# A change to a kernel

A Trainium2 kernel in raw Bass. Each change is traced through the code before it is run; then its result is given, and at the end why.

## The inputs

From the reference program:

~~~python
kernel_name = 'mk_conv_seq_d1_conv_nchw256_r4_8e952e'
~~~

The reference program's inputs, by name, type and shape:

~~~text
x: float32 [32, 64, 16, 16]
L0_conv_dw0_w: float32 [64, 1, 3, 3]
L0_conv_dw0_s: float32 [64]
L0_conv_dw0_b: float32 [64]
L0_conv_f0_w1: float32 [128, 64, 1, 1]
L0_conv_f0_s1: float32 [128]
L0_conv_f0_b1: float32 [128]
L0_conv_f0_w2: float32 [64, 128, 1, 1]
L0_conv_f0_s2: float32 [64]
L0_conv_f0_b2: float32 [64]
L0_conv_wq: float32 [64, 64]
L0_conv_wkv: float32 [128, 64]
L0_conv_pos: float32 [1, 49, 64]
L0_conv_scale_p: float32 [1, 1, 64]
L0_conv_dwc_w: float32 [16, 1, 5, 5]
L0_conv_dwc_b: float32 [16]
L0_conv_proj_w: float32 [64, 64]
L0_conv_proj_b: float32 [64]
L0_conv_dw1_w: float32 [64, 1, 3, 3]
L0_conv_dw1_s: float32 [64]
L0_conv_dw1_b: float32 [64]
L0_conv_f1_w1: float32 [128, 64, 1, 1]
L0_conv_f1_s1: float32 [128]
L0_conv_f1_b1: float32 [128]
L0_conv_f1_w2: float32 [64, 128, 1, 1]
L0_conv_f1_s2: float32 [64]
L0_conv_f1_b2: float32 [64]
~~~

## The kernel

This version passes the check below. Parts that the changes do not touch are left out, as marked.

~~~python
from contextlib import ExitStack
import numpy as np
import concourse.bass as bass
from concourse import mybir
F32 = mybir.dt.float32
BF16 = mybir.dt.bfloat16
ALU = mybir.AluOpType
ACT = mybir.ActivationFunctionType
AX_X = mybir.AxisListType.X
B, C, HW, HID = 32, 64, 16, 128
NH, HD, WR = 4, 16, 7
PX = HW * HW
NG = 8
GP = 2
GC = GP * PX
# ... lines 16 to 28 stand in the diff
def columns(table):
    at, out = 0, {}
# ... lines 31 to 36 left out
def shape_constants():
    c = np.zeros((128, CTOT), np.float32)
    def put(name):
# ... lines 40 to 45 stand in the diff
    n_band = tok // HW * WR + tok % HW - WR * wx
    pair, low = tok // 64, tok % 64
    bot_ok = low >= 32
    n_bot = (low // HW - 2) * WR + tok % HW - WR * wx
    same = wx[:, None] == wx[None]
# ... lines 51 to 68 left out
    for dy in range(5):
        for dx in range(5):
# ... lines 71 to 75 left out
    for y in range(WR):
        for dx in range(5):
            for x_out in range(HW):
                x_in = x_out + dx - 2
# ... lines 80 to 82 left out
class Count:
    def __init__(self, sem):
        self.sem, self.n = sem, 0
    def mark(self, ins):
        ins.then_inc(self.sem, 1)
# ... lines 88 to 101 stand in the diff
            return ctx.enter_context(nc.sbuf_tensor(name, list(shape), dt))
        def sem(name):
            return ctx.enter_context(nc.semaphore(name))
        ps = ctx.enter_context(nc.psum_tensor("ps", [128, 8 * 512], F32))
        def bank(k, n=1):
            return ps[:, 512 * k:512 * (k + n)]
        P_DW, P_H, P_QK, P_V = 0, 1, 3, 6
        cst = sb("cst", 128, CTOT)
        wts = sb("wts", 128, WTOT)
        def cc(name, p=128):
            a, b = CCOL[name]
            return cst[0:p, a:b]
        def ww(name, p=128):
# ... lines 115 to 128 stand in the diff
        wqk = sb("wqk_bd", 128, 4, C)
        wv = sb("wv_bd", 128, 2, C)
        projt = sb("projt", 128, 2, C)
        projc = sb("projc", 128, 1)
# ... lines 133 to 141 left out
        padr = sb("padr", 96, C)
# ... lines 143 to 153 left out
        vband = sb("vband", 128, NG, 8, C)
        vbot = sb("vbot", 128, NG, 2, C)
# ... lines 156 to 162 stand in the diff
        y = sb("y", 128, NG, GC)
        w1s = y[:, NG - 1, 0:256].rearrange("p (s n) -> p s n", s=2)
# ... lines 165 to 167 left out
        tbot = sb("tbot", 128, HD, 128)
        fmband = sb("fmband", TOK, NG * 8, C)
# ... lines 170 to 178 stand in the diff
        sq_ready, t3_ready, s6_ready = sem("sq_ready"), sem("t3_ready"), sem("s6_ready")
        ratio_ready, foc_ready, kf_ready = sem("ratio_ready"), sem("foc_ready"), sem("kf_ready")
        v_ready, vm_ready = sem("v_ready"), sem("vm_ready")
        kv_ps, kv_ready, ks_ps, prod_ready, q2_ready = sem("kv_ps"), sem("kv_ready"), sem("ks_ps"), sem("prod_ready"), sem("q2_ready")
        qt_ps, qt_ready, y_ps, y_ready = sem("qt_ps"), sem("qt_ready"), sem("y_ps"), sem("y_ready")
        fm_ps, fm_ready = sem("fm_ps"), sem("fm_ready")
        tp_ps, ysum_ready, pj_ps = sem("tp_ps"), sem("ysum_ready"), sem("pj_ps")
        stored = sem("stored")
# ... lines 187 to 240 stand in the diff
            eng.memset(projt[:, :, :], 0.0).then_inc(zeroed, 1)
            eng.memset(ones[:, :], 1.0).then_inc(zeroed, 1)
            eng.memset(tbot[:, :, :], 0.0).then_inc(zeroed, 1)
            eng.wait_ge(c_in, 16)
            def cubes(g):
                eng.wait_ge(sq_ready, g + 1)
                eng.wait_ge(tk_ready, g + 1)
                if g >= 2:
                    eng.wait_ge(q2_ready, g - 1)
                eng.tensor_tensor(t3[:, g % 2, :, :], sq[:, :, :], tqk[:, g % 2, :, :], ALU.mult).then_inc(t3_ready, 1)
            def halves2(g):
                if g >= 1:
                    eng.wait_ge(ratio_ready, g)
                eng.wait_ge(sq_ready, g + 1)
                halves = sq[:, :, :].rearrange("p t (s c) -> p (t s) c", c=C)
                eng.tensor_tensor(half2[:, :, :], halves[:, :, 0:C // 2], halves[:, :, C // 2:C], ALU.add).then_inc(half2_ready, 1)
            def halves6(g):
                eng.wait_ge(s6_ready, g + 1)
                halves = s6[:, :, :].rearrange("p t (s c) -> p (t s) c", c=C)
                eng.tensor_tensor(halves[:, :, 0:C // 2], halves[:, :, 0:C // 2], halves[:, :, C // 2:C], ALU.add).then_inc(half6_ready, 1)
            def mask_band(g):
# ... lines 262 to 268 left out
            def mask_bot(g):
                eng.wait_ge(v_ready, 2 * (g + 1))
                if g >= 1:
                    eng.wait_ge(kv_ps, g)
                for w in range(6):
# ... lines 274 to 336 stand in the diff
                    eng.wait_ge(h_ps, 2 * m + a + 1)
                    if m >= 2 and a == 0:
                        eng.wait_ge(f_ps, m - 1)
                    eng.activation(hid[:, m % 2, a, :], bank(P_H + a), ACT.Relu,
                                   bias=ww(f"f{s}b1")).then_inc(h_ready, 1)
            def take_v(g):
                eng.wait_ge(v_ps, g + 1)
                eng.activation(vband[:, g, :, :], ps[:, 512 * P_V:512 * P_V + 512].rearrange("p (s c) -> p s c", c=C),
                               ACT.Copy).then_inc(v_ready, 1)
                eng.activation(vbot[:, g, :, :], ps[:, 512 * P_V + 512:512 * P_V + 640].rearrange("p (s c) -> p s c", c=C),
                               ACT.Copy).then_inc(v_ready, 1)
            def squares(g):
                eng.wait_ge(tq_ready, g + 1)
                eng.wait_ge(tk_ready, g + 1)
                if g >= 1:
                    eng.wait_ge(ratio_ready, g)
                eng.activation(sq[:, :, :], tqk[:, g % 2, :, :], ACT.Square).then_inc(sq_ready, 1)
            def sixth(g):
                eng.wait_ge(t3_ready, g + 1)
                if g >= 1:
                    eng.wait_ge(ratio_ready, g)
                eng.activation(s6[:, :, :], t3[:, g % 2, :, :], ACT.Square).then_inc(s6_ready, 1)
            def ratio(g):
                eng.wait_ge(ratio_ready, g + 1)
                eng.activation(foc[:, g % 2, :], nrm[:, 3, :], ACT.Sqrt).then_inc(foc_ready, 1)
            def take_qt(g):
                eng.wait_ge(qt_ps, g + 1)
                eng.activation(qt[:, :, :], bank(P_V).rearrange("p (j n) -> p j n", j=GP), ACT.Copy).then_inc(qt_ready, 1)
            def take_kv(g):
# ... lines 366 to 368 left out
                src = ps[:, 512 * P_QK:512 * P_QK + 1536].rearrange("p (k n) -> p k n", k=3)[:, :, 0:384]
# ... lines 370 to 372 left out
                last.then_inc(kv_ready, 1)
            def take_y(g):
                eng.wait_ge(y_ps, g + 1)
                eng.activation(y[:, g, :], bank(P_V + 1), ACT.Copy).then_inc(y_ready, 1)
            def take_fm(c):
                eng.wait_ge(fm_ps, c + 1)
                half, part = chunk(c)
                if part < 4:
                    src = bank(FM_BANK[c])[0:TOK].rearrange("p (d s h) -> p s d h", d=4, h=NH)
                    dst = fmband[:, 32 * half:32 * half + 32, 16 * part:16 * part + 16]
                else:
                    src = bank(FM_BANK[c]).rearrange("p (d s h) -> p s d h", d=HD, h=NH)
                    dst = fmbot[:, 8 * half:8 * half + 8, :]
                eng.activation(dst.rearrange("p s (d h) -> p s d h", h=NH), src, ACT.Copy).then_inc(fm_ready, 1)
            def take_matrix(qs):
                for q in qs:
                    eng.wait_ge(matrix_ps, q + 1)
# ... lines 390 to 401 stand in the diff
                p = slice(64 * a, 64 * a + 64)
                for s in range(2):
                    eng.activation(w1t[p, s, a, :], bank(3)[p, 128 * s:128 * s + 128], ACT.Copy)
            eng.activation(w2t[:, :, :], bank(3)[:, 256:384].rearrange("p (s c) -> p s c", s=2), ACT.Copy)
            for a in range(2):
                p = slice(64 * a, 64 * a + 64)
                eng.activation(wv[p, a, :], bank(4)[p, 0:64], ACT.Copy)
                last = eng.activation(projt[p, a, :], bank(4)[p, 64:128], ACT.Copy)
            last.then_inc(blocks, 1)
# ... lines 411 to 418 stand in the diff
            eng.wait_ge(pos_ps, 1)
            for t in range(NT):
                k = t // 4
                last = eng.activation(pose[:, t, :], bank(5)[:, 256 + 64 * k:320 + 64 * k], ACT.Copy)
            last.then_inc(pos_read, 1)
# ... lines 424 to 492 stand in the diff
                s = m // NG
                for a in range(2):
                    eng.wait_ge(h_ready, 2 * m + a + 1)
                    last = eng.matmul(dw_bank(m)[64 * a:64 * a + 64], w2t[:, s, :], hid[:, m % 2, a, :], start=True, stop=True)
                last.then_inc(f_ps, 1)
            def by_token(g, o, w, n):
                for t in range(4):
                    at = PX * (t % 2) + TOK * (t // 2)
                    eng.matmul(ps[:, o + n * t:o + n * t + n], x2[:, g, at:at + 128], w, start=True, stop=True)
                for j in range(GP):
                    at = PX * j + PX - 64
# ... lines 504 to 506 left out
            def project_qk(g):
# ... lines 508 to 510 left out
                eng.wait_ge(res_ready, g + 1)
                if g >= 2:
                    eng.wait_ge(kv_ready, g - 1)
                by_token(g, 512 * P_QK, wqk[:, :, :].rearrange("p s c -> p (s c)"), 2 * TC).then_inc(qk_ps, 1)
            def pad_sums():
                eng.wait_ge(pads_focused, 1)
                eng.wait_ge(h_ready, 2)
                eng.matmul(bank(P_H)[0:96, 0:64], cc("pad_sum", 49), kpad[:, 5, :], start=True, stop=True).then_inc(pads_ps, 1)
            def project_v(g):
                if g == 0:
                    eng.wait_ge(band_matrix, 4)
                else:
                    eng.wait_ge(prod_ready, g)
                by_token(g, 512 * P_V, wv[:, :, :].rearrange("p s c -> p (s c)"), TC).then_inc(v_ps, 1)
# ... lines 525 to 565 left out
            def attend(g):
                eng.wait_ge(kv_ready, g + 1)
                eng.wait_ge(qt_ready, g + 1)
                for j in range(GP):
                    for wy in range(3):
                        for wx in range(3):
                            slot = (6 * j + 3 * wy + wx if wy < 2 else 12 + 3 * j + wx)
                            ry, rx = slice(WR * wy, min(WR * wy + WR, HW)), slice(WR * wx, min(WR * wx + WR, HW))
                            for a in range(2):
                                p = slice(64 * a, 64 * a + 64)
                                src = qt[p, j, :].rearrange("p (h w) -> p h w", w=HW)[:, ry, rx]
                                dst = ps[p, 512 * (P_V + 1) + PX * j:512 * (P_V + 1) + PX * j + PX]
                                dst = dst.rearrange("p (h w) -> p h w", w=HW)[:, ry, rx]
                                last = eng.matmul(dst, kv[p, slot, :], src, start=True, stop=True)
                last.then_inc(y_ps, 1)
            def window_conv(c):
# ... lines 582 to 589 stand in the diff
                if part < 4:
                    for d in range(4):
# ... lines 592 to 595 left out
                else:
                    for dc in range(HD):
                        last = eng.matmul(out_ps[:, 32 * dc:32 * dc + 32], tbot[:, dc, :],
                                          vbot[:, gs, :, NH * dc:NH * dc + NH].rearrange("p g s h -> p (g s) h"),
# ... lines 600 to 609 stand in the diff
                    b, j = divmod(t, 2)
                    s = 8 * g + 2 * t
                    last = eng.transpose(v[:, j, TOK * b:TOK * b + TOK],
                                         fmband[:, s:s + 2, :].rearrange("p s c -> p (s c)"), cc("ident", TOK)[:, 0:TOK])
# ... lines 614 to 625 stand in the diff
                eng.transpose(bank(3)[:, 128 * s:128 * s + 128], w1s[:, s, :], ident)
            for s in range(2):
# ... lines 628 to 630 left out
            eng.transpose(bank(4)[:, 64:128], ww("proj", 64), cc("ident", 64)[:, 0:64]).then_inc(vp_ps, 1)
# ... lines 632 to 636 left out
            eng.wait_ge(zeroed, 6)
            eng.transpose(bank(5)[:, 0:128], wqks[:, :], ident)
            eng.matmul(bank(5)[:, 128:192], ones[:, :], dinv[:, :], start=True, stop=True).then_inc(inv_ps, 1)
# ... lines 640 to 649 left out
            eng.wait_ge(blocks, 1)
# ... lines 651 to 657 left out
                last = eng.matmul(bank(5)[:, 256 + 64 * k:320 + 64 * k], cc("pos_sel", 49)[:, 128 * k:128 * k + 128],
                                  kpad[:, 0, :], start=True, stop=True)
# ... lines 660 to 674 stand in the diff
                if 0 <= g2:
                    turn_q(g2)
                ffn2(n)
                for k in FM_SLOTS.get(n, []):
# ... lines 679 to 759 stand in the diff
                eng.wait_ge(qk_ps, g + 1)
                if g >= 2:
                    eng.wait_ge(t3_ready, g - 1)
                src = ps[:, 512 * P_QK:512 * P_QK + 1280].rearrange("p (t n) -> p t n", t=NT)
# ... lines 764 to 766 left out
            def k_raw(g):
# ... lines 768 to 770 left out
                src = ps[:, 512 * P_QK:512 * P_QK + 1280].rearrange("p (t n) -> p t n", t=NT)
                eng.tensor_tensor(kraw[:, :, :].rearrange("p t (a c) -> p t a c", a=2),
                                  src[:, :, TC:2 * TC].rearrange("p t (a c) -> p t a c", a=2),
                                  pose[:, :, :].unsqueeze(2).broadcast_to([128, NT, 2, C]), ALU.add).then_inc(kraw_ready, 1)
            def k_t(g):
# ... lines 776 to 782 left out
            def norm2(g):
                eng.wait_ge(half2_ready, g + 1)
                step.mark(eng.tensor_reduce(nrm[:, 0, :], half2[:, :, :], AX_X, ALU.add))
            def norm6(g):
                eng.wait_ge(half6_ready, g + 1)
                link(eng.tensor_reduce(nrm[:, 1, :], s6[:, :, :].rearrange("p t (s c) -> p (t s) c", c=C)[:, :, 0:C // 2], AX_X, ALU.add))
                link(eng.reciprocal(nrm[:, 2, :], nrm[:, 1, :]))
                eng.tensor_tensor(nrm[:, 3, :], nrm[:, 0, :], nrm[:, 2, :], ALU.mult).then_inc(ratio_ready, 1)
# ... lines 791 to 793 left out
            def k_focus(g):
                eng.wait_ge(foc_ready, g + 1)
                if g >= 1:
                    eng.wait_ge(kv_ps, g)
                eng.tensor_tensor(kf[:, :, :].rearrange("p t (a c) -> p t a c", a=2),
                                  t3[:, g % 2, :, TC:2 * TC].rearrange("p t (a c) -> p t a c", a=2),
                                  ratio_of(g, 1, C), ALU.mult).then_inc(kf_ready, 1)
            def q_dot(g):
                eng.wait_ge(ks_ps, g + 1)
                o = 512 * P_V
                eng.tensor_tensor(q2[:, :, :], ps[:, o:o + 640].rearrange("p (t n) -> p t n", t=NT),
                                  t3[:, g % 2, :, 0:TC], ALU.mult).then_inc(prod_ready, 1)
            def q_scale(g):
# ... lines 807 to 816 left out
            def q_final(g):
                eng.wait_ge(dve_step, step.den)
# ... lines 819 to 824 left out
            def add_fm(g):
                eng.wait_ge(tp_ps, g + 1)
                eng.wait_ge(y_ready, g + 1)
                eng.tensor_tensor(y[:, g, :], y[:, g, :], turn_bank(g), ALU.add).then_inc(ysum_ready, 1)
# ... lines 829 to 848 stand in the diff
            last.then_inc(scaled, 1)
# ... lines 850 to 856 stand in the diff
            link(eng.reciprocal(sp[:, 5:6], sp[:, 5:6]))
# ... lines 858 to 861 left out
            link(eng.scalar_tensor_tensor(sp[:, 7:8], ww("scale"), 0.0, sp[:, 6:7], ALU.max, ALU.add))
# ... lines 863 to 870 stand in the diff
                eng.tensor_copy(wqk[p, a:a + 3:2, :], bank(5)[p, 0:128].rearrange("p (s c) -> p s c", s=2))
            link(eng.tensor_copy(bc[:, :], bank(5)[:, 128:192]))
            eng.tensor_tensor(kpad[:, 0, :], ww("pos", 49), bc[0:49, :], ALU.mult).then_inc(pos_ready, 1)
# ... lines 874 to 880 stand in the diff
            link(eng.tensor_reduce(kpn[:, 0:1], kpad[:, 3, :], AX_X, ALU.add))
# ... lines 882 to 884 left out
            link(eng.reciprocal(kpn[:, 1:2], kpn[:, 1:2]))
# ... lines 886 to 892 stand in the diff
            def copy_bottom_matrix():
                eng.wait_ge(band_matrix, 4)
                eng.tensor_copy(tbot[32:64, :, 32:64], tband[0:32, :, 0:32])
# ... lines 896 to 902 stand in the diff
                for rest in ((32, 64), (64,)):
                    for at in rest:
                        p = slice(at, at + 32)
                        link(eng.tensor_tensor(padr[p, :], padr[p, :], padrhs[p, 0, :], ALU.subtract))
                        link(eng.tensor_copy(padrhs[p, 0, :], padr[p, :]))
# ... lines 908 to 980 stand in the diff
    f = {k.replace("L0_conv_", ""): np.ascontiguousarray(v) for k, v in inputs.items()}
# ... lines 982 to 985 left out
    def put(name, value, times=1):
        a, b = WCOL[name]
        value = value.reshape(value.shape[0], -1)
        for k in range(times):
            n = value.shape[0]
            w[n * k:n * k + n, a:a + value.shape[1]] = value
        return w[:, a:b]
    def put_twice(name, value):
        a, b = WCOL[name]
        n = value.shape[1]
# ... lines 996 to 1003 stand in the diff
        put(f"f{s}b2", f[f"f{s}_b2"], 2)
# ... lines 1005 to 1022 left out
~~~

## The check

Each version is built for the chip and then run in the instruction-level simulator with its race detector on. The run must end, and the outputs must be finite and agree with the reference within bounds. A version can fail by a data race, a semaphore race, a deadlock, NaN or inf, wrong values, a read of memory that it has not written, or a refusal by the build. The simulator fills memory that was never written with NaN and refuses most reads of bytes that still belong to an earlier tile. The race detector takes semaphore waits and drains, with what follows from them, as order. Queue order serves between TensorE's matmuls and transposes, except in the row-tile case below; on another engine it does not order a compute instruction's write after an earlier compute instruction's read, whatever the distance. It also counts as data races, when nothing orders them, two engines on one PSUM bank and 32-partition quadrant, reads included; two matmuls from different row tiles of one tiling mode into one bank and quadrant; and two Pool instructions in which different Q7 cores both read or both write the same 16 partitions, the cores being counted from each operand's start partition. A wait on an engine's compute instruction covers its earlier compute instructions. Most reads of SBUF or PSUM bytes last written under another tensor's name are refused, padding included.

## Change 1, to the kernel above

~~~diff
--- before.py
+++ after.py
@@ -16,13 +16,13 @@
 TOK = WR * HW
 NT = 5
 TC = 2 * C
-PITCH = HW + 1
-PROWS = 2 * HW + 1
-PADDED = 3 + (PROWS + 2) * PITCH
+GAP = PX + HW
+RING = 3
+TILES = 4
 EPS = 1e-6
-CONSTS = [("ident", 128), ("mask_band", 128), ("mask_bot", 128), ("head_mask", NH),
+CONSTS = [("ident", 128), ("eye3", 32), ("mask_band", 128), ("mask_bot", 128), ("head_mask", NH),
           ("win_band", 3), ("win_bot", 6), ("pos_sel", 256), ("pad_sum", 96), ("pad_of", 256), ("s1", WR * 35)]
-WEIGHTS = [("dw0w", 9), ("dw0s", 1), ("dw0b", 1), ("dw1w", 9), ("dw1s", 1), ("dw1b", 1),
+WEIGHTS = [("dw0w", 6), ("dw0s", 2), ("dw0b", 1), ("dw1w", 6), ("dw1s", 2), ("dw1b", 1),
            ("f0b1", 1), ("f0s1", 1), ("f0b2", 1), ("f0s2", 1), ("f1b1", 1), ("f1s1", 1), ("f1b2", 1), ("f1s2", 1),
            ("scale", 1), ("dwcb", 1), ("projb", 1), ("dwcw", 16), ("pos", 64),
            ("w1_0", 128), ("w1_1", 128), ("w2_0", 128), ("w2_1", 128), ("wqk", 128), ("wv", 128), ("proj", 128)]
@@ -40,6 +40,7 @@
         a, b = CCOL[name]
         return c[:, a:b]
     put("ident")[:] = np.eye(128)
+    put("eye3")[0:96] = np.tile(np.eye(32), (3, 1))
     tok = np.arange(128)
     band_ok = tok < TOK
     wx = np.minimum(tok % HW // WR, 2)
@@ -88,14 +89,7 @@
         self.n += 1
         return self.n
 def window_block_kernel(nc, x, weights, consts, s2_in, out):
-    TAP_ORDER = [0, 2, 6, 8]
-    PE_TAPS = [TAP_ORDER[:k] for k in (2, 3, 1, 1, 1, 2, 1, 1, 3, 3, 1, 2, 3, 3, 3, 3)]
-    TAPS = [[t for t in range(9) if t not in PE_TAPS[m]] for m in range(2 * NG)]
-    POOLED = [3, 4, 10, 11]
-    def first_on_vector(m):
-        return 2 if m in POOLED else 1
-    MOST = [max(map(len, PE_TAPS[:NG])), max(map(len, PE_TAPS[NG:]))]
-    x_v = x.rearrange("(g j a) c h w -> g (a c) j (h w)", j=GP, a=2)
+    x_v = x.rearrange("(g i) (e c) h w -> g c (i e) (h w)", i=2 * GP, e=2)
     out_v = out.rearrange("(g j a) c h w -> g (a c) j (h w)", j=GP, a=2)
     with ExitStack() as ctx:
         def sb(name, *shape, dt=F32):
@@ -115,14 +109,13 @@
             a, b = WCOL[name]
             return wts[0:p, a:b]
         ident = cc("ident")
-        xin = sb("xin", 128, NG, GC)
-        xp = sb("xp", 128, 2, PADDED)
-        acc = sb("acc", 128, 2, PROWS * HW)
+        xr = sb("xr", 96, RING, 2 * TILES, GAP)
+        x3 = sb("x3", 128, 2, GP, GAP)
         x1 = sb("x1", 128, 2, GC)
         hid = sb("hid", 128, 2, 2, GC)
         x2 = sb("x2", 128, NG, GC)
-        dwf = sb("dwf", 128, 2, 9)
-        diag = sb("diag", 128, sum(MOST), 128)
+        dwr = sb("dwr", 96, 2, 2, 3)
+        dwst = sb("dwst", 96, 2, 2, 3, 32)
         w1t = sb("w1t", 128, 2, 2, 128)
         w2t = sb("w2t", 128, 2, C)
         wqks = sb("wqks", 128, 128)
@@ -156,7 +149,6 @@
         vmb = sb("vmb", 128, 3, 8, C)
         vmt = sb("vmt", 128, 6, 2, C)
         kv = sb("kv", 128, 18, C)
-        tapx = sb("tapx", 128, PROWS * HW)
         den = sb("den", 128, 5, 40)
         q2 = sb("q2", 128, NT, TC)
         qt = sb("qt", 128, GP, PX)
@@ -170,9 +162,9 @@
         fmbot = sb("fmbot", 128, NG * 2, C)
         s2 = fmband[0:35, 0:HW * TOK // C, :].rearrange("p s c -> p (s c)")
         w_in, c_in, s2_arrived = sem("w_in"), sem("c_in"), sem("s2_arrived")
-        x_in = [sem(f"x_in{g}") for g in range(NG)]
-        zeroed = sem("zeroed")
-        xp_ready, dw_ps, x1_ready = sem("xp_ready"), sem("dw_ps"), sem("x1_ready")
+        xr_in = [sem(f"xr_in{k}") for k in range(RING)]
+        zeroed, xr_zero = sem("zeroed"), sem("xr_zero")
+        x3_ready, dw_ps, x1_ready = sem("x3_ready"), sem("dw_ps"), sem("x1_ready")
         h_ps, h_ready, f_ps, res_ready = sem("h_ps"), sem("h_ready"), sem("f_ps"), sem("res_ready")
         qk_ps, v_ps, tq_ready, kraw_ready, tk_ready = sem("qk_ps"), sem("v_ps"), sem("tq_ready"), sem("kraw_ready"), sem("tk_ready")
         half2_ready, half6_ready = sem("half2_ready"), sem("half6_ready")
@@ -187,54 +179,77 @@
         exp_ready, ln_ready, pad_root, band_matrix = sem("exp_ready"), sem("ln_ready"), sem("pad_root"), sem("band_matrix")
         ffn_ps, vp_ps, spread_ps, projc_ps, inv_ps = sem("ffn_ps"), sem("vp_ps"), sem("spread_ps"), sem("projc_ps"), sem("inv_ps")
         pos_ps, pads_ps, matrix_ps = sem("pos_ps"), sem("pads_ps"), sem("matrix_ps")
-        acc_added, tap_product = sem("acc_added"), sem("tap_product")
-        folded, acc_started = sem("folded"), sem("acc_started")
         rows_ready, pos_read, projc_read = sem("rows_ready"), sem("pos_read"), sem("projc_read")
-        abs_ready, u_ready, scaled, diag_ready, blocks = sem("abs_ready"), sem("u_ready"), sem("scaled"), sem("diag_ready"), sem("blocks")
+        abs_ready, u_ready, scaled, taps_ready, blocks = sem("abs_ready"), sem("u_ready"), sem("scaled"), sem("taps_ready"), sem("blocks")
         inv_ready, pos_ready, e_ready = sem("inv_ready"), sem("pos_ready"), sem("e_ready")
         pad_ratio, pads_focused, set_up, bottom_matrix = sem("pad_ratio"), sem("pads_focused"), sem("set_up"), sem("bottom_matrix")
-        dve_step = sem("dve_step")
-        FM_SLOTS = {4: [0], 5: [1, 2], 6: [3, 4], 8: [5], 9: [6, 7], 10: [8, 9]}
+        dve_step, pads_taken = sem("dve_step"), sem("pads_taken")
+        FM_SLOTS = {4: [0, 1], 5: [2, 3, 4], 8: [5, 6], 9: [7, 8, 9]}
         MATRIX_BANK = [1, 2, 6, 7]
-        FM_BANK = [1, 1, 2, 1, 2, 1, 1, 2, 3, 4]
+        FM_BANK = [1, 2, 1, 2, 1, 1, 2, 1, 2, 1]
         FM_PARTS = [2, 0, 1, 3, 4, 0, 2, 3, 1, 4]
-        MIXED = NG + 2
         SLOTS = 2 * NG
+        LATE = NG + 2
+        LEAD = 2
+        DW_BANK = [0] * LATE + [7, 0, 5, 6, 7, 0]
         def chunk(c):
             return c // 5, FM_PARTS[c]
         def chunks_before(n):
             return sum(len(chunks) for slot, chunks in FM_SLOTS.items() if slot < n)
         def dw_bank(m):
-            return bank(7 if m >= MIXED and m % 2 == 0 else P_DW)
+            return bank(DW_BANK[m])
+        def bank_before(m):
+            return max((k for k in range(m) if DW_BANK[k] == DW_BANK[m]), default=-1)
         def turn_bank(g):
-            return bank(1 if g < 4 else 3 + g % 2)
+            return bank(1 if g < 4 else 3)
         def project_bank(g):
-            return bank(2 if g < 4 else 5 + g % 2)
+            return bank(2 if g < 4 else 4)
+        def loads(m):
+            return 16 * sum(3 if k < NG else 3 * TILES for k in range(m % RING, m + 1, RING))
         block = ctx.enter_context(nc.Block())
-        def padded(m):
-            v = xp[:, m % 2, 1 + PITCH:1 + PITCH + GP * (HW + 1) * PITCH]
-            return v.rearrange("p (j h w) -> p j h w", j=GP, w=PITCH)[:, :, 0:HW, 0:HW]
-        def tap_rows(m, tap):
-            dy, dx = tap // 3 - 1, tap % 3 - 1
-            at = 1 + (1 + dy) * PITCH + dx
-            return xp[:, m % 2, at:at + PROWS * PITCH].rearrange("p (r w) -> p r w", w=PITCH)[:, :, 0:HW]
-        def shifted(m, tap):
-            dy, dx = tap // 3 - 1, tap % 3 - 1
-            at = 1 + (1 + dy) * PITCH + dx
-            full = xp[:, m % 2, :]
-            return bass.AP(full.tensor, full.offset + at, [list(full.ap[0]), [(HW + 1) * PITCH, GP], [PITCH, HW], [1, HW]])
+        def taps_of(m, tile, dx):
+            v = xr[:, m % RING, :, 0:PX]
+            v = v.rearrange("p (j t) n -> p t j n", j=GP) if m < NG else v.rearrange("p (t j) n -> p t j n", j=GP)
+            v = v[:, tile].rearrange("p j (h w) -> p j h w", w=HW)
+            return v[:, :, :, max(dx, 0):HW + min(dx, 0)]
         @block.sync
         def _(eng):
             eng.dma_start(wts[:, :], weights).then_inc(w_in, 16)
+            def load(m):
+                if m == 0:
+                    eng.wait_ge(xr_zero, 2)
+                if m >= RING:
+                    eng.wait_ge(dw_ps, m - RING + 1)
+                at = xr[:, m % RING, :, :]
+                eng.dma_start(at[32:64, :, 0:PX], x_v[m]).then_inc(xr_in[m % RING], 16)
+                eng.dma_start(at[0:32, :, HW:PX], x_v[m][:, :, 0:PX - HW]).then_inc(xr_in[m % RING], 16)
+                eng.dma_start(at[64:96, :, 0:PX - HW], x_v[m][:, :, HW:PX]).then_inc(xr_in[m % RING], 16)
+            def spread(m):
+                g = m - NG
+                eng.wait_ge(x3_ready, g + 1)
+                eng.wait_ge(dw_ps, m - RING + 1)
+                at = xr[:, m % RING, :, :].rearrange("p (t j) n -> p t (j n)", j=GP)
+                n = GP * GAP
+                for tile in range(TILES):
+                    src = x3[32 * tile:32 * tile + 32, g % 2, :, :].rearrange("p j n -> p (j n)")
+                    eng.dma_start(at[32:64, tile, 0:n], src).then_inc(xr_in[m % RING], 16)
+                    eng.dma_start(at[0:32, tile, HW:n], src[:, 0:n - HW]).then_inc(xr_in[m % RING], 16)
+                    eng.dma_start(at[64:96, tile, 0:n - HW], src[:, HW:n]).then_inc(xr_in[m % RING], 16)
+            def store(g):
+                eng.wait_ge(res_ready, NG + g + 1)
+                eng.dma_start(out_v[g], y[:, g, :].rearrange("p (j n) -> p j n", j=GP)).then_inc(stored, 16)
+            for m in range(NG):
+                load(m)
             for g in range(NG):
-                eng.dma_start(xin[:, g, :].rearrange("p (j n) -> p j n", j=GP), x_v[g]).then_inc(x_in[g], 16)
-            for g in range(NG):
-                eng.wait_ge(res_ready, NG + g + 1)
-                eng.dma_start(out_v[g], xin[:, g, :].rearrange("p (j n) -> p j n", j=GP)).then_inc(stored, 16)
+                spread(NG + g)
+                if g >= LEAD:
+                    store(g - LEAD)
+            for g in range(NG - LEAD, NG):
+                store(g)
             eng.wait_ge(stored, 16 * NG)
         @block.gpsimd
         def _(eng):
-            eng.memset(xp[:, :, :], 0.0).then_inc(zeroed, 1)
+            eng.memset(x3[:, :, :, PX:GAP], 0.0).then_inc(zeroed, 1)
             eng.memset(w1t[:, :, :, :], 0.0).then_inc(zeroed, 1)
             eng.memset(wqk[:, :, :], 0.0).then_inc(zeroed, 1)
             eng.memset(wv[:, :, :], 0.0).then_inc(zeroed, 1)
@@ -274,63 +289,22 @@
                     last = eng.tensor_scalar(vmt[:, w, :, :], vbot[:, g, :, :], cc("win_bot")[:, w:w + 1], 0.0,
                                              ALU.mult, ALU.add)
                 last.then_inc(vm_ready, 1)
-            def add_tap(m):
-                eng.wait_ge(acc_started, m + 1)
-                eng.wait_ge(tap_product, POOLED.index(m) + 1)
-                eng.tensor_tensor(acc[:, m % 2, :], acc[:, m % 2, :], tapx[:, :], ALU.add).then_inc(acc_added, 1)
-            for n in range(1, NG - 1):
-                g1 = n - 1
-                cubes(g1)
-                halves2(g1)
-                if n + 1 in POOLED:
-                    add_tap(n + 1)
-                halves6(g1)
-                mask_bot(g1)
-                mask_band(g1)
-            for n in range(NG - 1, NG + 2):
-                g1 = n - 1
-                if g1 < NG:
-                    halves2(g1)
-                    cubes(g1)
-                    mask_band(g1)
-                    mask_bot(g1)
-                if n + 1 in POOLED:
-                    add_tap(n + 1)
-                if g1 < NG:
-                    halves6(g1)
-            for n in range(NG + 2, SLOTS):
-                if n + 1 in POOLED:
-                    add_tap(n + 1)
+            for g in range(NG):
+                cubes(g)
+                halves2(g)
+                halves6(g)
+                mask_bot(g)
+                mask_band(g)
         @block.scalar
         def _(eng):
             eng.dma_start(cst[:, :], consts).then_inc(c_in, 16)
             eng.dma_start(s2[:, :], s2_in).then_inc(s2_arrived, 16)
-            def pad(g):
-                eng.wait_ge(x_in[g], 16)
-                if g == 0:
-                    eng.wait_ge(zeroed, 1)
-                if g >= 2:
-                    eng.wait_ge(x1_ready, g - 1)
-                    eng.wait_ge(dw_ps, g - 1)
-                eng.activation(padded(g), xin[:, g, :].rearrange("p (j h w) -> p j h w", j=GP, h=HW),
-                               ACT.Copy).then_inc(xp_ready, 1)
-            def start_acc(m):
+            def widened(m):
                 s = m // NG
-                eng.wait_ge(xp_ready, m + 1)
-                if m % NG == 0:
-                    eng.wait_ge(folded, s + 1)
+                eng.wait_ge(dw_ps, m + 1)
                 if m >= 2:
-                    eng.wait_ge(x1_ready, m - 1)
-                k = TAPS[m][0]
-                eng.activation(acc[:, m % 2, :].rearrange("p (r w) -> p r w", w=HW), tap_rows(m, k), ACT.Identity,
-                               bias=ww(f"dw{s}b"), scale=dwf[:, s, k:k + 1]).then_inc(acc_started, 1)
-                if m in POOLED:
-                    at = POOLED.index(m)
-                    if at >= 1:
-                        eng.wait_ge(acc_added, at)
-                    k = TAPS[m][1]
-                    eng.activation(tapx[:, :].rearrange("p (r w) -> p r w", w=HW), tap_rows(m, k), ACT.Copy,
-                                   scale=dwf[:, s, k:k + 1]).then_inc(tap_product, 1)
+                    eng.wait_ge(h_ps, 2 * (m - 1))
+                eng.activation(x1[:, m % 2, :], dw_bank(m), ACT.Identity, bias=ww(f"dw{s}b")).then_inc(x1_ready, 1)
             def hidden(m):
                 s = m // NG
                 for a in range(2):
@@ -390,12 +364,11 @@
                     src = bank(MATRIX_BANK[q])[0:TOK, 0:448].rearrange("p (x y d) -> p d y x", x=4, y=WR)
                     dst = tband[:, :, :].rearrange("p d (y x) -> p d y x", x=HW)[:, :, :, 4 * q:4 * q + 4]
                     eng.activation(dst, src, ACT.Copy).then_inc(band_matrix, 1)
-            pad(0)
-            start_acc(0)
             eng.wait_ge(abs_ready, 1)
             eng.activation(sp[:, 1:2], sp[:, 0:1], ACT.Exp, scale=-1.0).then_inc(exp_ready, 1)
             eng.wait_ge(u_ready, 1)
             eng.activation(sp[:, 3:4], sp[:, 2:3], ACT.Ln).then_inc(ln_ready, 1)
+            widened(0)
             eng.wait_ge(zeroed, 5)
             eng.wait_ge(vp_ps, 1)
             for a in range(2):
@@ -411,8 +384,6 @@
             eng.wait_ge(spread_ps, 1)
             eng.activation(rrow[:, :, :], bank(7)[0:35, 0:WR * HD].rearrange("p (y d) -> p y d", d=HD),
                            ACT.Copy).then_inc(rows_ready, 1)
-            pad(1)
-            start_acc(1)
             take_matrix((0, 1))
             hidden(0)
             take_matrix((2,))
@@ -424,69 +395,57 @@
             eng.wait_ge(pad_ratio, 1)
             eng.activation(kpn[:, 2:3], kpn[:, 3:4], ACT.Sqrt).then_inc(pad_root, 1)
             take_matrix((3,))
-            for n in range(1, NG - 1):
+            for n in range(1, LATE):
                 g1, g2 = n - 1, n - 2
-                squares(g1)
-                take_v(g1)
-                pad(n + 1)
-                start_acc(n + 1)
+                if g1 < NG:
+                    squares(g1)
+                widened(n)
+                if g1 < NG:
+                    take_v(g1)
                 if 0 <= g2:
                     take_kv(g2)
                 hidden(n)
                 if 0 <= g2:
                     take_qt(g2)
-                sixth(g1)
-                for k in FM_SLOTS.get(n, []):
-                    take_fm(k)
-                ratio(g1)
-                if 0 <= g2:
-                    take_y(g2)
-            for n in range(NG - 1, NG + 2):
-                g1, g2 = n - 1, n - 2
-                if g1 < NG:
-                    squares(g1)
-                    take_v(g1)
-                take_kv(g2)
-                start_acc(n + 1)
-                hidden(n)
-                take_qt(g2)
                 if g1 < NG:
                     sixth(g1)
                 for k in FM_SLOTS.get(n, []):
                     take_fm(k)
-                take_y(g2)
                 if g1 < NG:
                     ratio(g1)
-            for n in range(NG + 2, SLOTS):
-                if n < SLOTS - 1:
-                    start_acc(n + 1)
-                for k in FM_SLOTS.get(n, []):
-                    take_fm(k)
+                if 0 <= g2:
+                    take_y(g2)
+            widened(LATE)
+            for n in range(LATE, SLOTS):
+                if n + 1 < SLOTS:
+                    widened(n + 1)
                 hidden(n)
         @block.tensor
         def _(eng):
             def conv(m):
-                s, g = divmod(m, NG)
-                eng.wait_ge(xp_ready, m + 1)
-                if m == next(k for k in range(MIXED, MIXED + 2) if k % 2 == 0):
+                s = m // NG
+                eng.wait_ge(xr_in[m % RING], loads(m))
+                if DW_BANK[m] == 7 and bank_before(m) < 0:
                     eng.wait_ge(y_ready, NG)
-                elif m > MIXED:
-                    eng.wait_ge(res_ready, m - 1)
-                elif m >= 1:
-                    eng.wait_ge(res_ready, m)
-                taps = PE_TAPS[m]
-                for i, tap in enumerate(taps):
-                    last = eng.matmul(dw_bank(m), diag[:, MOST[0] * s + i, :], shifted(m, tap), start=(i == 0), stop=(i == len(taps) - 1))
+                elif bank_before(m) >= 0:
+                    eng.wait_ge(res_ready, bank_before(m) + 1)
+                for dx in (0, -1, 1):
+                    for tile in range(TILES):
+                        dst = dw_bank(m)[32 * tile:32 * tile + 32].rearrange("p (r w) -> p r w", w=HW)
+                        last = eng.matmul(dst[:, :, max(-dx, 0):HW - max(dx, 0)], dwst[:, s, tile % 2, dx + 1, :],
+                                          taps_of(m, tile, dx), start=(dx == 0), stop=(dx == 1))
                 last.then_inc(dw_ps, 1)
             def ffn1(m):
                 s = m // NG
                 eng.wait_ge(x1_ready, m + 1)
                 if m >= 1:
                     eng.wait_ge(h_ready, 2 * m)
+                if m == 1:
+                    eng.wait_ge(pads_taken, 1)
                 if m > min(FM_SLOTS):
                     eng.wait_ge(fm_ready, chunks_before(m))
-                if NG <= m + 1 < NG + 4:
-                    eng.wait_ge(xp_ready, m + 2)
+                if 0 <= m + LEAD - NG < 4:
+                    eng.wait_ge(x3_ready, m + LEAD - NG + 1)
                 for a in range(2):
                     eng.matmul(bank(P_H + a), w1t[:, s, a, :], x1[:, m % 2, :], start=True, stop=True).then_inc(h_ps, 1)
             def ffn2(m):
@@ -582,8 +541,9 @@
                 half, part = chunk(c)
                 if c == 0:
                     eng.wait_ge(bottom_matrix, 1)
-                if FM_BANK[c] >= 3:
-                    eng.wait_ge(kv_ready, NG)
+                same = [k for k in range(c) if FM_BANK[k] == FM_BANK[c]]
+                if same:
+                    eng.wait_ge(fm_ready, same[-1] + 1)
                 eng.wait_ge(v_ready, 8 * (half + 1))
                 gs = slice(4 * half, 4 * half + 4)
                 out_ps = bank(FM_BANK[c])
@@ -600,10 +560,10 @@
                                           start=True, stop=True)
                 last.then_inc(fm_ps, 1)
             def turn_fm(g):
-                eng.wait_ge(fm_ready, chunks_before(g + NG - 1))
-                eng.wait_ge(h_ready, 2 * (g + NG - 1))
-                if g >= 6:
-                    eng.wait_ge(ysum_ready, g - 1)
+                eng.wait_ge(fm_ready, chunks_before(g + NG - LEAD))
+                eng.wait_ge(h_ready, 2 * (g + NG - LEAD))
+                if g >= 1:
+                    eng.wait_ge(ysum_ready, g)
                 v = turn_bank(g).rearrange("p (j n) -> p j n", j=GP)
                 eng.transpose(v[:, :, PX - 64:PX], fmbot[:, 2 * g:2 * g + 2, :].rearrange("p s c -> p (s c)"), ident)
                 for t in range(4):
@@ -614,12 +574,12 @@
                 last.then_inc(tp_ps, 1)
             def project(g):
                 eng.wait_ge(ysum_ready, g + 1)
-                if g >= 6:
-                    eng.wait_ge(xp_ready, NG + g - 1)
+                if g >= 1:
+                    eng.wait_ge(x3_ready, g)
                 eng.matmul(project_bank(g), projt[:, :, :].rearrange("p a c -> p (a c)"), y[:, g, :],
                            start=True, stop=True).then_inc(pj_ps, 1)
             eng.wait_ge(c_in, 16)
-            eng.wait_ge(diag_ready, 1)
+            eng.wait_ge(taps_ready, 1)
             conv(0)
             eng.wait_ge(scaled, 1)
             for s in range(2):
@@ -660,15 +620,21 @@
             last.then_inc(pos_ps, 1)
             ffn2(0)
             matrix(3)
-            for n in range(1, NG - 1):
-                g1, g2 = n - 1, n - 2
-                project_qk(g1)
+            for n in range(1, LATE):
+                g1, g2, c = n - 1, n - 2, n + LEAD - NG
+                if g1 < NG:
+                    project_qk(g1)
                 if n == 1:
                     pad_sums()
+                if 0 <= c:
+                    turn_fm(c)
                 if 0 <= g2:
                     key_sum(g2)
                 conv(n)
-                project_v(g1)
+                if g1 < NG:
+                    project_v(g1)
+                if 0 <= c:
+                    project(c)
                 if 0 <= g2:
                     key_value(g2)
                 ffn1(n)
@@ -679,81 +645,35 @@
                     window_conv(k)
                 if 0 <= g2:
                     attend(g2)
-            for n in range(NG - 1, NG + 2):
-                g1, g2, c = n - 1, n - 2, n + 1 - NG
-                if g1 < NG:
-                    project_qk(g1)
-                turn_fm(c)
-                conv(n)
-                key_sum(g2)
-                if g1 < NG:
-                    project_v(g1)
-                project(c)
-                key_value(g2)
-                turn_q(g2)
-                ffn1(n)
-                ffn2(n)
-                for k in FM_SLOTS.get(n, []):
-                    window_conv(k)
-                attend(g2)
-            for n in range(NG + 2, SLOTS):
-                c = n + 1 - NG
+            conv(LATE)
+            for n in range(LATE, SLOTS):
+                c = n + LEAD - NG
                 if c < NG:
                     turn_fm(c)
-                conv(n)
+                if n + 1 < SLOTS:
+                    conv(n + 1)
+                ffn1(n)
                 if c < NG:
                     project(c)
-                for k in FM_SLOTS.get(n, []):
-                    window_conv(k)
-                ffn1(n)
                 ffn2(n)
         @block.vector
         def _(eng):
             step = Count(dve_step)
             def link(ins):
                 eng.wait_ge(dve_step, step.mark(ins))
-            def fold(s):
-                link(eng.tensor_scalar(dwf[:, s, :], ww(f"dw{s}w"), ww(f"dw{s}s"), None, ALU.mult))
-                eng.tensor_scalar(dwf[:, s, 4:5], dwf[:, s, 4:5], 1.0, None, ALU.add).then_inc(folded, 1)
-                eng.wait_ge(folded, s + 1)
-            def diagonals(s):
-                for i, tap in enumerate(TAP_ORDER[:MOST[s]]):
-                    last = eng.tensor_scalar(diag[:, MOST[0] * s + i, :], ident, dwf[:, s, tap:tap + 1], None, ALU.mult)
-                return last
-            def tap(m, i):
-                s = m // NG
-                k = TAPS[m][i]
-                a = acc[:, m % 2, :].rearrange("p (r w) -> p r w", w=HW)
-                w = dwf[:, s, k:k + 1]
-                if i == first_on_vector(m):
-                    if m in POOLED:
-                        eng.wait_ge(acc_added, POOLED.index(m) + 1)
-                    else:
-                        eng.wait_ge(acc_started, m + 1)
-                else:
-                    eng.wait_ge(dve_step, step.last)
-                step.mark(eng.scalar_tensor_tensor(a, tap_rows(m, k), w, a, ALU.mult, ALU.add))
-                step.last = step.n
-            done = [first_on_vector(m) for m in range(SLOTS)]
-            def taps(m, count):
-                if m < SLOTS:
-                    for i in range(done[m], min(done[m] + count, len(TAPS[m]))):
-                        tap(m, i)
-                        done[m] += 1
-            def combine(m):
-                eng.wait_ge(dw_ps, m + 1)
-                eng.wait_ge(dve_step, step.last)
-                if m >= 2:
-                    eng.wait_ge(h_ps, 2 * (m - 1))
-                full = acc[:, m % 2, :]
-                a = bass.AP(full.tensor, full.offset, [list(full.ap[0]), [(HW + 1) * HW, GP], [1, PX]])
-                eng.tensor_tensor(x1[:, m % 2, :].rearrange("p (j n) -> p j n", j=GP),
-                                  dw_bank(m).rearrange("p (j n) -> p j n", j=GP), a, ALU.add).then_inc(x1_ready, 1)
+            def spread_taps(s):
+                link(eng.tensor_tensor(dwr[:, s, :, :], ww(f"dw{s}w", 96).rearrange("p (e x) -> p e x", e=2),
+                                       ww(f"dw{s}s", 96).unsqueeze(2).broadcast_to([96, 2, 3]), ALU.mult))
+                link(eng.tensor_scalar(dwr[32:64, s, :, 1], dwr[32:64, s, :, 1], 1.0, None, ALU.add))
+                return eng.tensor_tensor(dwst[:, s, :, :, :].rearrange("p e x c -> p (e x) c"),
+                                         cc("eye3", 96).unsqueeze(1).broadcast_to([96, 6, 32]),
+                                         dwr[:, s, :, :].rearrange("p e x -> p (e x)").unsqueeze(2).broadcast_to([96, 6, 32]),
+                                         ALU.mult)
             def residual(m):
                 s, g = divmod(m, NG)
                 eng.wait_ge(f_ps, m + 1)
                 eng.wait_ge(x1_ready, m + 1)
-                dst = x2[:, g, :] if s == 0 else xin[:, g, :]
+                dst = x2[:, g, :] if s == 0 else y[:, g, :]
                 eng.scalar_tensor_tensor(dst, dw_bank(m), ww(f"f{s}b2"), x1[:, m % 2, :], ALU.add, ALU.add)\
                    .then_inc(res_ready, 1)
             def q_t(g):
@@ -829,20 +749,20 @@
             def attended(g):
                 m = NG + g
                 eng.wait_ge(pj_ps, g + 1)
-                eng.wait_ge(dw_ps, m - 1)
-                eng.wait_ge(x1_ready, m - 1)
-                for j in range(GP):
-                    last = eng.scalar_tensor_tensor(padded(m)[:, j], project_bank(g)[:, PX * j:PX * j + PX]
-                                                    .rearrange("p (h w) -> p h w", w=HW), projc[:, 0:1],
-                                                    x2[:, g, PX * j:PX * j + PX].rearrange("p (h w) -> p h w", w=HW),
-                                                    ALU.add, ALU.add)
-                last.then_inc(xp_ready, 1)
+                if g == 0:
+                    eng.wait_ge(zeroed, 1)
+                else:
+                    eng.wait_ge(xr_in[(m - 2) % RING], loads(m - 2))
+                eng.scalar_tensor_tensor(x3[:, g % 2, :, 0:PX], project_bank(g).rearrange("p (j n) -> p j n", j=GP),
+                                         projc[:, 0:1], x2[:, g, :].rearrange("p (j n) -> p j n", j=GP),
+                                         ALU.add, ALU.add).then_inc(x3_ready, 1)
+            eng.memset(xr[0:32, :, :, 0:HW], 0.0).then_inc(xr_zero, 1)
+            eng.memset(xr[64:96, :, :, PX - HW:PX], 0.0).then_inc(xr_zero, 1)
             eng.wait_ge(w_in, 16)
             link(eng.tensor_scalar(sp[:, 4:5], ww("scale"), -1.0, None, ALU.mult))
             eng.tensor_tensor(sp[:, 0:1], ww("scale"), sp[:, 4:5], ALU.max).then_inc(abs_ready, 1)
-            fold(0)
             eng.wait_ge(c_in, 16)
-            diagonals(0).then_inc(diag_ready, 1)
+            spread_taps(0).then_inc(taps_ready, 1)
             for s in range(2):
                 eng.tensor_scalar(w1s[:, s, :], ww(f"w1_{s}"), ww(f"f{s}s1"), None, ALU.mult)
                 last = eng.tensor_scalar(w2s[:, s, :], ww(f"w2_{s}", 64), ww(f"f{s}s2", 64), None, ALU.mult)
@@ -850,7 +770,6 @@
             eng.wait_ge(exp_ready, 1)
             eng.tensor_scalar(sp[:, 2:3], sp[:, 1:2], 1.0, None, ALU.add).then_inc(u_ready, 1)
             eng.wait_ge(u_ready, 1)
-            taps(0, 2)
             link(eng.tensor_scalar(sp[:, 5:6], sp[:, 2:3], 1.0, None, ALU.subtract))
             link(eng.tensor_scalar(sp[:, 6:7], sp[:, 5:6], 0.0, None, ALU.is_equal))
             link(eng.tensor_tensor(sp[:, 5:6], sp[:, 5:6], sp[:, 6:7], ALU.add))
@@ -863,8 +782,6 @@
             link(eng.reciprocal(inv[:, :], sp[:, 7:8]))
             eng.tensor_scalar(wqks[:, :], ww("wqk"), inv[:, 0:1], None, ALU.mult)
             eng.tensor_scalar(dinv[:, :], cc("ident", 64)[:, 0:64], inv[0:64, 0:1], None, ALU.mult).then_inc(inv_ready, 1)
-            taps(0, 9)
-            combine(0)
             eng.wait_ge(inv_ps, 1)
             for a in range(2):
                 p = slice(64 * a, 64 * a + 64)
@@ -874,7 +791,6 @@
             for a in range(2):
                 last = eng.tensor_scalar(etile[:, a, :], bc[:, :], EPS, None, ALU.mult)
             last.then_inc(e_ready, 1)
-            taps(1, 1)
             link(eng.tensor_scalar(kpad[:, 1, :], ww("pos", 49), 0.0, EPS, ALU.max, ALU.add))
             link(eng.tensor_tensor(kpad[:, 2, :], kpad[:, 1, :], bc[0:49, :], ALU.mult))
             link(eng.tensor_tensor(kpad[:, 3, :], kpad[:, 2, :], kpad[:, 2, :], ALU.mult))
@@ -886,7 +802,6 @@
             eng.tensor_tensor(kpn[:, 3:4], kpn[:, 0:1], kpn[:, 1:2], ALU.mult).then_inc(pad_ratio, 1)
             eng.wait_ge(projc_ps, 1)
             eng.tensor_tensor(projc[:, :], bank(3)[:, 0:1], ww("projb"), ALU.add).then_inc(projc_read, 1)
-            taps(1, 3)
             residual(0)
             eng.wait_ge(pad_root, 1)
             eng.tensor_scalar(kpad[:, 5, :], kpad[:, 4, :], kpn[:, 2:3], None, ALU.mult).then_inc(pads_focused, 1)
@@ -896,7 +811,8 @@
                 eng.tensor_copy(tbot[96:128, :, 96:128], tband[0:32, :, 0:32]).then_inc(bottom_matrix, 1)
             def take_pad_sums():
                 eng.wait_ge(pads_ps, 1)
-                link(eng.tensor_copy(padr[:, :], bank(P_H)[0:96, 0:64]))
+                eng.tensor_copy(padr[:, :], bank(P_H)[0:96, 0:64]).then_inc(pads_taken, 1)
+                eng.wait_ge(pads_taken, 1)
             def pads():
                 eng.tensor_copy(pad_of[:, :, :], cc("pad_of", 96).rearrange("p (k n) -> p k n", k=2))
                 link(eng.tensor_copy(padrhs[:, 0, :], padr[:, :]))
@@ -908,73 +824,34 @@
                 for s in range(1, 8):
                     last = eng.tensor_copy(padrhs[:, s, :], padrhs[:, 0, :])
                 last.then_inc(set_up, 1)
-            for n in range(1, NG - 1):
-                g1, g2 = n - 1, n - 2
-                k_raw(g1)
-                q_t(g1)
-                k_t(g1)
-                if 0 <= g2:
+            for n in range(1, SLOTS):
+                g1, g2, c = n - 1, n - 2, n + LEAD - NG
+                if g1 < NG:
+                    k_raw(g1)
+                    q_t(g1)
+                    k_t(g1)
+                if 0 <= c < NG:
+                    add_fm(c)
+                if 0 <= g2 < NG:
                     q_dot(g2)
                 if n == 2:
                     copy_bottom_matrix()
-                taps(n, 9)
                 if n == 1:
                     take_pad_sums()
-                combine(n)
-                if n == 1:
                     pads()
                 if n == 3:
-                    fold(1)
-                    diagonals(1)
-                if 0 <= g2:
+                    spread_taps(1).then_inc(taps_ready, 1)
+                if 0 <= g2 < NG:
                     q_scale(g2)
                     q_final(g2)
-                residual(n)
-                taps(n + 1, 1)
-                norm2(g1)
-                taps(n + 1, 2)
-                norm6(g1)
-                taps(n + 1, 1)
-                k_focus(g1)
-            for n in range(NG - 1, NG + 2):
-                g1, g2, c = n - 1, n - 2, n + 1 - NG
-                if g1 < NG:
-                    q_t(g1)
-                    k_raw(g1)
-                    k_t(g1)
-                taps(n, 1)
-                add_fm(c)
-                q_dot(g2)
-                q_scale(g2)
-                taps(n, 1)
-                attended(c)
-                q_final(g2)
-                taps(n, 9)
-                combine(n)
+                if 0 <= c < NG:
+                    attended(c)
                 if g1 < NG:
                     norm2(g1)
-                taps(n + 1, 3)
                 residual(n)
                 if g1 < NG:
                     norm6(g1)
-                taps(n + 1, 1)
-                if g1 < NG:
                     k_focus(g1)
-            for n in range(NG + 2, SLOTS):
-                c = n + 1 - NG
-                if n > MIXED:
-                    residual(n - 1)
-                if c < NG:
-                    add_fm(c)
-                taps(n, 9)
-                combine(n)
-                if c < NG:
-                    attended(c)
-                taps(n + 1, 1)
-                taps(n + 1, 1)
-                taps(n + 1, 1)
-                taps(n + 1, 1)
-            residual(SLOTS - 1)
 def kernel(**inputs):
     import concourse.bacc as bacc
     from concourse.bass_utils import run_bass_kernel_spmd
@@ -996,8 +873,8 @@
         w[0:value.shape[0], a:a + n] = value
         w[0:value.shape[0], a + n:b] = value
     for s in range(2):
-        put(f"dw{s}w", f[f"dw{s}_w"].reshape(C, 9), 2)
-        put(f"dw{s}s", f[f"dw{s}_s"], 2)
+        put(f"dw{s}w", f[f"dw{s}_w"].reshape(2, 32, 3, 3).transpose(2, 1, 0, 3).reshape(96, 6))
+        put(f"dw{s}s", np.ascontiguousarray(f[f"dw{s}_s"].reshape(2, 32).T), 3)
         put(f"dw{s}b", f[f"dw{s}_b"], 2)
         put(f"f{s}b1", f[f"f{s}_b1"])
         put(f"f{s}s1", f[f"f{s}_s1"])
~~~

### Trace

1. Hunks in order.
- Constants: `GAP` = 272, `RING` = 3, `TILES` = 4; `eye3` added; `dw{s}w` 6 columns, `dw{s}s` 2.
- `x_v` becomes `g c (i e) (h w)`, 32 partitions by 8 planes.
- `xin`, `xp`, `acc`, `tapx`, `dwf`, `diag` go; `xr` [96,3,8,272], `x3`, `dwr`, `dwst` come.
- Semaphores: `xr_in[0..2]`, `xr_zero`, `x3_ready`, `taps_ready`, `pads_taken`; new `FM_SLOTS`, `FM_BANK`, `DW_BANK`, turn and project banks.
- Sync: `load`, `spread`, `store` from `y`.
- Pool: memset of the `x3` gaps, one plain loop.
- Scalar: `widened` reads `dw_bank(m)` into `x1`.
- Tensor: `conv` as 12 matmuls; waits of `ffn1`, `window_conv`, `turn_fm`, `project`; loops with `LEAD` = 2.
- Vector: `spread_taps`, `residual` into `y`, `attended` into `x3`, two `xr` memsets, merged loop.
- Host: tap layout `(dy c)` by `(e dx)`.

2. DMA counting on `xr_in`. `loads(0)` = 48, `loads(3)` = 96, `loads(8)` = 16·(3+3+12) = 288, `loads(15)` = 16·(3+3+3+12+12+12) = 720. Can an early increment fill a count? `load(m)` and `spread(m)` wait `dw_ps >= m-2`, so conv(m-3), which waited for the slot's full earlier total, has finished. Each wait equals everything issued on that slot, so only full completion meets it.

3. Written bytes of `xr`. `taps_of` reads columns 0:256 of each plane on partitions 0:96. Loads fill 32:64 whole, 0:32 from column 16, 64:96 up to 240; the memsets fill the rest, ordered by `xr_zero >= 2` at `load(0)`. In `spread`, n = 544: the up-shifted copy puts the zero gap `x3[256:272]` at 272:288, row 0 of j = 1; the down-shifted copy puts it at 240:256 and 512:528. Columns 0:16 of even planes keep the memset zeros. All read bytes are written under `xr`; the gaps of `x3` come from the Pool memset, waited at `attended(0)`.

4. Values. Partitions 0:32 hold the row above, matching `transpose(2, 1, 0, 3)` with dy first. Tile t of m < 8 is plane 4j + t, image 2j + t//2, half t%2, matching `(a c)` and `dwst[:, s, tile % 2, ...]`. For dx = -1 the output columns are 1:16 and the input 0:15, weight index 0. The centre +1 lands on `dwr[32:64, s, :, 1]`. The four groups sit in separate quadrants; the Trainium skill, "PSUM — Partial Sum Buffer", says a starting matmul clears bits only in the quadrants it writes, and dx = 0 covers all 512 columns first. The sums accumulate correctly. All 12 share row tile 0.

5. `spread_taps`. Two `link`s order `dwr` before the product; `conv(0)` follows `taps_ready >= 1`. No wait names `taps_ready >= 2`: is `dwst[:, 1]` ordered before `conv(8)`? It is written at n = 3; `conv(8)` waits `res_ready >= 8` (`bank_before(8)` = 7), a later vector instruction that covers it.

6. `x1` slot reuse. The removed `combine(m)` wrote `x1` on the vector engine; `widened(m)` now writes it on scalar with waits `dw_ps >= m+1` and `h_ps >= 2(m-1)`. The other reader of `x1[:, m % 2]` is `residual(m-2)` on vector. Is that read ordered before the write? For m ≤ 9, `conv(m)` waits `res_ready >= m`, which closes it. For the late trips `DW_BANK[10..15]` = 7, 0, 5, 6, 7, 0:
- m = 10: waits `y_ready >= 8`. `attend(7)` follows `conv(9)` on TensorE, which waited `res_ready >= 9`; residual(8) is covered.
- m = 11: `bank_before` = 9, `res_ready >= 10`; residual(9) covered.
- m = 12: bank 5, `bank_before` = -1, not bank 7, so no bank wait. Only `xr_in[0] >= loads(12)`.
- m = 13: bank 6, likewise.
- m = 14: `bank_before` = 10, `res_ready >= 11`; residual(12) is not named.
- m = 15: `res_ready >= 12`; residual(13) is not named.

7. Indirect order for m = 12. `widened(12)` must follow residual(10). The vector order at trip n is `add_fm(n-6)`, `attended(n-6)`, `residual(n)`. TensorE trip 11 runs `turn_fm(5)`, `conv(12)`. `turn_fm(5)` waits `fm_ready`, `h_ready >= 22` and `ysum_ready >= 5`; that is `add_fm(4)`, trip 10, ahead of residual(10). `spread(12)` waits `x3_ready >= 5`, `attended(4)`, also ahead of residual(10), and `dw_ps >= 10`. On sync it follows `store(1)` (order: spread(11), store(1), spread(12)), which waits `res_ready >= 10`, residual(9) only. On scalar, `widened(12)` follows `hidden(10)`, whose waits are `h_ps` and `f_ps >= 9`; `h_ps >= 22` is `ffn1(10)`, whose `x3_ready` condition (10+2-8 = 4, not < 4) is off. Every chain stops at residual(9) or `attended(4)`. Residual(10) itself waits `f_ps >= 11`, and `ffn2(10)` precedes `conv(12)`, so the read of `x1[:, 0]` by residual(10) and the write by `widened(12)` both hang from `ffn2(10)` with no wait between them. This is an unordered write after read across two engines.

8. The same gap later. `widened(13)` against residual(11): `spread(13)` waits `attended(5)` and follows `store(2)`, `res_ready >= 11`, residual(10); `turn_fm(6)` waits `add_fm(5)`. All precede residual(11). m = 14 and 15 repeat the pattern, each one residual short.

9. Earlier PSUM conflicts, which would come first.
- Bank 0: conv(m) after residual(`bank_before(m)`); `ffn2(m)` after `h_ready`, which follows `ffn1(m)` and so `widened(m)`. Residual follows `f_ps`. Ordered.
- Banks 1/2: `window_conv` waits for the previous take on its bank, and follows `ffn2(n)`, which waited for both `hidden` halves. `ffn1(5)` waits `fm_ready >= 2`, `ffn1(6)` 5, `ffn1(9)` 7, `ffn1(10)` 10. `ffn1(6)` waits `x3_ready >= 1`, after `add_fm(0)` and `attended(0)`. `pads_taken` guards `ffn1(1)`.
- `turn_fm(2)` at n = 8 needs chunks 0..4 only; `turn_fm(4)` waits `fm_ready >= 10`.
- Banks 3, 5, 6 late: `take_kv(7)` and `take_qt(7)` are covered through `attend(7)`; `q_dot(7)` precedes `add_fm(4)` on vector.
- The lines of `key_sum`, `key_value`, `turn_q` are left out.

10. `x3` and `y`. `attended(g)` waits `loads(6+g)`, the spread of g-2 for g ≥ 2. `residual(8+g)` writes `y[:, g]` after `attended(g)` waited `pj_ps`, so `project(g)` has read it; `store` waits `res_ready`.

11. Deadlock. `load(7)` needs conv(4); `spread(8)` needs `attended(0)` (vector trip 6) and conv(5); `attended(1)` needs `load(7)`. `store(0)` needs residual(8), which needs only spread(8), issued earlier. `turn_fm(0)` needs `hidden(5)` and take of chunk 4, both scalar trip 5. `norm2(g)` before `residual` needs `squares(g)`, first in the scalar trip. No cycle appears.

12. Build and space. Added per partition: `xr` 26112 B, `x3` 4352 B, `dwst` 1536 B; removed: `xin` 16384, `xp` 4784, `acc` 4224, `tapx` 2112, `diag` 3072 B. Net growth is about 1.5 KiB; the total cannot be formed. Two-input vector operands all start at partition 0; outputs start at 0/32/64/96.

13. Weighing. The values trace correct through the convolution, no cycle shows, and a build refusal has no printed cause. The missing order between residual(10) and `widened(12)` on `x1[:, 0]` is absent on every schedule, since between these two engines the detector counts only waits and drains, with what follows from them. The forecast is a data race, met first at m = 12.

Verdict before the run: it fails with a data race (chance of passing: 5 in 100).

### Result

The version failed with a data race.

~~~text
RaceCondition: Single-core race (core 0)
WRITE(x1) without proper synchronization with prior op READ(x1) which is DVE instruction #202, but this WRITE is only synchronized with DVE instructions through #201.
Prior Instruction I-2427 : DVE TensorScalarPtr wait:S[x1_ready]>=11 out=[dt.float32@y_set+1024:[[4096, 128], [1, 512]]] in=[dt.float32@ps_set+3584:[[4096, 128], [1, 512]], dt.float32@wts_set+24:[[1005, 128], [1, 1]], dt.float32@x1_set:[[1024, 128], [1, 512]]] op0=AluOpType.add reverse0=False op1=AluOpType.add reverse1=False apply_transpose=False is_tensor_scalar_addr=False is_scalar_tensor_tensor=True is_tensor_tensor_scan=False negate_second_output=False  update:S[res_ready]++1
Current Instruction I-712 : ACT Activation wait:S[h_ps]>=22 out=[dt.float32@x1_set:[[1024, 128], [1, 512]]] in=[dt.float32@ps_set+2560:[[4096, 128], [1, 512]], dt.float32@wts_set+17:[[1005, 128], [1, 1]], 1, 0] func=ActivationFunctionType.Identity  update:S[x1_ready]++1
~~~

## Trying a fix

Step 7 found this fault. The DVE read waiting on `x1_ready` >= 11 is residual(10), instruction #202; the ACT write to the same `x1` slot waits on `h_ps` >= 22 and is `widened(12)`, covered only through #201. `widened(m)` must wait for residual(m-2); step 8's later trips need that too.

~~~diff
--- before.py
+++ after.py
@@ -305,4 +305,5 @@
                 if m >= 2:
                     eng.wait_ge(h_ps, 2 * (m - 1))
+                    eng.wait_ge(res_ready, m - 1)
                 eng.activation(x1[:, m % 2, :], dw_bank(m), ACT.Identity, bias=ww(f"dw{s}b")).then_inc(x1_ready, 1)
             def hidden(m):
~~~

Residual(m-2) raises `res_ready` to m-1, so the wait closes every reuse of `x1`, m = 12 to 15 included. Only the vector engine raises that count, in order. No cycle appears: residual(m-2) needs `ffn2(m-2)` and thus `hidden(m-2)`, which the scalar queue runs before `widened(m)`. No space is added. What remains is a fault in the last trips or a left-out line that this race hid; the traced bank reuse there holds, so a pass is likely. Chance of passing: 85 in 100.

The patched version passed the check.

The pass confirms that the added `res_ready` wait closes the race, and that the trips after m = 12 hide no second fault the check can find; the patched version was not run on a chip. It cures the fault and keeps the whole change. It gives up only the freedom of `widened(m)` to run ahead of `residual(m-2)`, which the shared slot forbids. The older `h_ps` wait is now implied, and harmless.

## Why change 1 failed

The rule comes from the check: a write needs an order made of semaphore waits or drains, with what follows from them, after each earlier read of the same bytes by another engine. Of the two trip-10 readers of `x1[:, 0]`, `ffn1(10)` and residual(10), `h_ps >= 22` speaks for `ffn1(10)` alone. Before the change `conv(m)` gave the order for `residual(m-2)` on the late trips, through `eng.wait_ge(res_ready, m - 1)`, and `combine(m)` followed it through `dw_ps`.

A chip is exposed too (not run): the Trainium skill, "Trainium Architecture — The Big Picture", says engines synchronize only through semaphores, so a late vector engine could add trip 12's `x1` into `y[:, 2]`.

The trace in hindsight. Step 6 found that `conv(12)` has no bank wait, and step 7 decided the case by following each indirect chain. One remark of step 12 is too wide: two-input vector operands start at partition 0 only in the lines the change adds, while the unchanged `tensor_tensor` on `padr[p, :]` and `padrhs[p, 0, :]` in `pads` starts both inputs at partition 32 or 64. It does not touch the verdict.

The gaps of step 8 at m = 13, 14 and 15 hold on recount, though no run reports them; the patched version closes them with the same wait. Step 9 rested partly on the left-out lines of `key_sum`, `key_value` and `turn_q`, and step 12 could not form the space total. The failing version built, which settles space. The pass of the patched version settles, for the simulator, the values, the bank order and the absence of a deadlock.

To carry over. When a change reassigns PSUM banks or moves the writer of a two-slot buffer to another engine, list every reader of the slot and check trip by trip that a wait reaches each one. The bank-reuse wait that also gave that order drops out on the first trip on a fresh bank (m = 12 and 13). On a longer rotation it names too old a reader (m = 14 and 15).
